# A change to a kernel

A Trainium2 kernel in raw Bass. Each change is traced through the code before it is run; then its result is given, and at the end why.

## The inputs

From the reference program:

~~~python
kernel_name = 'mk_decoder_postln_d1_seqx_r8_2cd312'
~~~

The reference program's inputs, by name, type and shape:

~~~text
x: float32 [16, 256, 128]
ctx_768: float32 [16, 64, 96]
mask_BxS_bk0: bool [16, 256]
L0_attn_Wq: float32 [128, 128]
L0_attn_bq: float32 [128]
L0_attn_Wk: float32 [128, 128]
L0_attn_bk: float32 [128]
L0_attn_Wv: float32 [128, 128]
L0_attn_bv: float32 [128]
L0_attn_gamma: float32 [128]
L0_attn_beta: float32 [128]
L0_xattn_Wq: float32 [128, 128]
L0_xattn_Wkv: float32 [256, 96]
L0_ffn_ln1_w: float32 [2, 128]
L0_ffn_ln1_b: float32 [2, 128]
L0_ffn_ln2_w: float32 [2, 128]
L0_ffn_ln2_b: float32 [2, 128]
L0_ffn_wq: float32 [2, 128, 128]
L0_ffn_wk: float32 [2, 128, 128]
L0_ffn_wv: float32 [2, 128, 128]
L0_ffn_wo: float32 [2, 128, 128]
L0_ffn_bq: float32 [2, 128]
L0_ffn_bk: float32 [2, 128]
L0_ffn_bv: float32 [2, 128]
L0_ffn_bo: float32 [2, 128]
L0_ffn_gate_w: float32 [2, 128, 8]
L0_ffn_gate_b: float32 [2, 8]
L0_ffn_e_w1: float32 [2, 8, 128, 512]
L0_ffn_e_b1: float32 [2, 8, 512]
L0_ffn_e_w2: float32 [2, 8, 512, 128]
L0_ffn_e_b2: float32 [2, 8, 128]
~~~

## The kernel

This version passes the check below. Parts that the changes do not touch are left out, as marked.

~~~python
from contextlib import ExitStack
import numpy as np
import concourse.bass as bass
from concourse import mybir
ALU = mybir.AluOpType
ACT = mybir.ActivationFunctionType
AX = mybir.AxisListType
F32 = mybir.dt.float32
F32R = mybir.dt.float32r
U8 = mybir.dt.uint8
U32 = mybir.dt.uint32
P = 128
B = 16
T = 256
NT = T // P
C = 128
H = 16
DH = C // H
S4 = 4
TC = 64
CC = 96
E = 8
FF = 512
FC = FF // P
K2 = 2
TILES = (K2 * B * T + E * (T - 1)) // T
BIAS_ROWS = (("a_bk", C), ("a_bv", C), ("l0_bv", C), ("l0_bo", C), ("l1_bv", C), ("l1_bo", C), ("m0_b2", E * C))
M0_B2 = sum(width for _, width in BIAS_ROWS[:-1])
WIN = 3
HROWS = WIN * DH
MROW = S4 * HROWS
MREND = MROW + 8
PASSES = B // 2
SCALE = float(DH) ** -0.5
BIG = float(2 ** 32)
HIDE = -1.0e30
LANES = 3
RING = 12
class AT:
    fetch = -29
    prepare = -23
    normalise = -21
    transpose = -19
    project = -16
    split = -15
    spread = -14
    stack = -8
    values_in = {"self": 2, "ffn": 2, "ctx": 0}
ROUNDS = {"self": 12, "ffn": 12, "ctx": 4}
SLOTS = {"self": 12, "ffn": 12, "ctx": 7}
ATTEND = {"self": 17, "ffn": 17, "ctx": 10}
PV_LAG = 2
OUTPUT_SLOTS = {"self": 11, "ffn": 5, "ctx": 7}
PV_GROUPS = {"self": (1, 1, 1, 1, 2, 2, 3, 3, 3, 3, 4, 4), "ctx": (1, 1, 2, 2)}
PV_GROUPS["ffn"] = PV_GROUPS["self"]
SCORE_ROUNDS = [(s, t, u) for s in range(S4) for t, u in ((0, None), (1, 0), (1, 1))]
class Unit:
    def __init__(self, kind, wq, wk, wv, wo=None, bq=None, bk=None, bk2=None, bv2=None, bo2=None, ln_w=None, ln_b=None):
        self.kind, self.n, self.attend, self.groups = kind, ROUNDS[kind], ATTEND[kind], PV_GROUPS[kind]
        self.outputs = self.attend + self.n + PV_LAG
        self.wq, self.wk, self.wv, self.wo = wq, wk, wv, wo
        self.bq, self.bk, self.bk2, self.bv2, self.bo2 = bq, bk, bk2, bv2, bo2
        self.ln_w, self.ln_b = ln_w, ln_b
class Signal:
    def __init__(self, sem, units, per=1):
        self.sem, self.before, total = sem, [], 0
        for unit in units:
            self.before.append(total)
            total += per if isinstance(per, int) else per.get(unit.kind, 0)
    def at(self, g, n=1):
        return self.before[g] + n
class LaneSignal:
    def __init__(self, sems, units, per):
        self.sems, self.value, totals = sems, [], [0] * len(sems)
        for g, unit in enumerate(units):
            totals[g % len(sems)] += 16 * (per if isinstance(per, int) else per.get(unit.kind, 0))
            self.value.append(totals[g % len(sems)])
    def sem(self, g):
        return self.sems[g % len(self.sems)]
    def at(self, g):
        return self.value[g]
class Bank:
    def __init__(self, tensor):
        self.tensor, self.sem, self.value = tensor, None, 0
    def take(self, pe):
        if self.sem is not None:
            pe.wait_ge(self.sem, self.value)
    def until(self, sem, value):
        self.sem, self.value = sem, value
# ... lines 90 to 102 left out
def rest(slots):
    for _ in range(slots):
        yield
def decoder(nc, ins, out):
    top = ExitStack()
    with top:
        def semaphore(name):
            return top.enter_context(nc.semaphore(name))
        def const(name, shape, dtype=F32):
            return top.enter_context(nc.sbuf_tensor(name, shape, dtype))
        sem_setup_dma, sem_late_dma = semaphore("setup_loaded"), semaphore("late_weights_loaded")
        sem_setup, sem_setup_pool, sem_rows_cleared = (semaphore(n) for n in ("setup_step", "setup_pool_step", "rows_cleared"))
        banks = [top.enter_context(nc.psum_tensor(n, [P, 512], F32))
                 for n in ("scores0", "scores1", "scores2", "weights0", "weights1", "values", "tokens", "mixed")]
        score_banks, weight_banks, OB, tokens, mixed = banks[0:3], banks[3:5], banks[5], banks[6], banks[7]
        scratch_x2 = [nc.dram_tensor(f"scratch_x2_{n}", [PASSES, P, NT, C], F32).ap() for n in range(2)]
        scratch_a = [nc.dram_tensor(f"scratch_a_{n}", [PASSES, P, NT, C], F32).ap() for n in range(2)]
        scratch_b = [nc.dram_tensor(f"scratch_b_{n}", [PASSES, P, NT, C], F32).ap() for n in range(2)]
        scratch_x1 = nc.dram_tensor("scratch_x1", [B, P, NT, C], F32).ap()
        windows = [nc.dram_tensor(f"windows{n}", [S4, WIN, DH * S4, 2 * T], F32).ap() for n in range(2)]
        routed_rows = nc.dram_tensor("routed_rows", [E * B * T + T, C], F32).ap()
        expert_rows = nc.dram_tensor("expert_rows", [TILES * T, C], F32).ap()
# ... lines 125 to 131 left out
        pads = const("pads", [P, B, NT])
        keeps = const("keeps", [P, B, NT])
        keybias = const("keybias", [P, B, NT])
        ctxT = const("ctxT", [CC, B, 2, TC])
        K = [const(f"keys{n}", [P, H, T], F32R) for n in range(LANES)]
        Q = [const(f"queries{n}", [P, S4, T], F32R) for n in range(LANES)]
        V = [const(f"v{n}", [P, NT, H, 32]) for n in range(LANES)]
        VX = [const(f"ctx_v{n}", [P, H // 2, 32]) for n in range(LANES)]
        probs = const("probs", [P, RING, 512])
        W = const("parts", [P, 4, 2 * T], F32R)
        QK = const("queries_keys_taken", [P, 2 * T])
        srcT = [const(f"srcT{n}", [P, T]) for n in range(LANES)]
        keeprows = [const(f"keeprows{n}", [P, T], F32R) for n in range(2)]
        xin = [const(f"xin{n}", [P, NT, C]) for n in range(LANES)]
        resid = [const(f"resid{n}", [P, NT, C]) for n in range(LANES)]
        tok = [const(f"tok{n}", [P, NT, C]) for n in range(2)]
# ... lines 148 to 150 left out
        O = [const(f"o{n}", [P, 512]) for n in range(2)]
        AO = [const(f"ao{n}", [P, NT, C]) for n in range(2)]
# ... lines 153 to 227 left out
        pool_step = semaphore("pool_step")
        ones_row = const("ones_row", [1, P])
        def ones_against_maxima(dve, n, heads=S4):
            for a in range(heads):
                i = dve.tensor_scalar(K[n][MROW:MREND, 4 * a:4 * a + 4, :],
                                      max_rows[MROW:MREND, 0:1, None].to_broadcast([MREND - MROW, S4, T]),
                                      max_rows[MROW:MREND, 1 + a:2 + a], None, ALU.mult)
            return i
        setup_ctx = ExitStack()
        with setup_ctx, nc.Block() as block:
            hide_image = setup_ctx.enter_context(nc.sbuf_tensor("hide_image", [P, P], F32))
            max_row_part = setup_ctx.enter_context(nc.sbuf_tensor("max_row_part", [P, S4, 2], F32))
            @block.sync
            def _(sp):
                for dst, src in early:
                    sp.dma_start(dst, src).then_inc(sem_setup_dma, 16)
# ... lines 244 to 286 left out
            def _(dve):
                for n in range(LANES):
                    dve.memset(K[n][:].bitcast(F32), 0.0)
                dve.memset(ones2[:].bitcast(F32), 1.0)
                dve.memset(max_rows[:, 0:1], 1.0)
                dve.wait_ge(sem_setup_pool, 4)
                dve.tensor_copy(hide[:], hide_image[:])
                dve.tensor_copy(ident_r[:], ident[:])
                dve.tensor_reduce(max_rows[:, 1:1 + S4], max_row_part[:], AX.X, ALU.add).then_inc(sem_setup, 1)
                dve.wait_ge(sem_setup, 1)
        with nc.Block() as block:
            @block.sync
            def _(sp):
                sp.wait_ge(sem_setup, 3)
                sp.dma_start(row_parts[1:2, :].bitcast(F32), low_rows.bitcast(F32)).then_inc(sem_setup_dma, 16)
                sp.wait_ge(sem_setup_dma, 16 * (len(early) + 1))
# ... lines 303 to 316 left out
        units = [Unit("self", w["a_wq"], w["a_wk"], w["a_wv"], bq=w["a_bq"], bk2=w["a_bk_parts"], bv2=w["a_bv_parts"])] * B
# ... lines 318 to 323 left out
        for g, U in enumerate(units):
            at = first_slot[g - 1] + units[g - 1].n + (3 if units[g - 1].kind == "ctx" else 0) if g % (3 * B) else 0
            if g % (3 * B):
                last = units[g - 1]
                at = max(at, first_slot[g - 1] + last.attend + last.n - U.attend,
                         first_slot[g - 1] + last.outputs + OUTPUT_SLOTS[last.kind] - U.outputs - 2)
            if g % (3 * B) >= LANES:
                before = units[g - LANES]
                at = max(at, first_slot[g - LANES] + before.attend + before.n - 1 - AT.stack)
            first_slot.append(at)
        def signal(name, per=1):
            return Signal(semaphore(name), units, per)
        def transfers(name, lanes_of, per):
            return LaneSignal([semaphore(f"{name}{n}") for n in range(lanes_of)], units, per)
        fetched, resid_loaded, stored = transfers("fetched", LANES, 1), transfers("resid_loaded", LANES, 1), transfers("stored", 2, 1)
        windows_stored, stacked = transfers("windows_stored", 2, S4), transfers("stacked", LANES, S4 + 1)
        maxrows_placed = transfers("maxrows_placed", LANES, S4)
        tok_ready, transposed, src_ready = signal("tok_ready"), signal("transposed"), signal("src_ready")
        projected, qk_taken = signal("projected"), signal("qk_taken")
        high_ready, split_ready, high_copied = signal("high_ready"), signal("split_ready"), signal("high_copied")
        values_projected, values_taken = signal("values_projected"), signal("values_taken")
        scores_ready, max_taken = signal("scores_ready", ROUNDS), signal("max_taken", ROUNDS)
        maxparts_ready, maxT_ready, maxrows_taken = signal("maxparts_ready"), signal("maxT_ready"), signal("maxrows_taken")
        st_ready, exp_done = signal("st_ready", ROUNDS), signal("exp_done", ROUNDS)
        masked = signal("masked", {"self": 12, "ffn": 12})
        pv_done = signal("pv_done", {kind: groups[-1] for kind, groups in PV_GROUPS.items()})
        o_taken, oT_ready, ao_ready = signal("o_taken"), signal("oT_ready"), signal("ao_ready")
        aoT_ready, aoT_taken, y_ready = (signal(n, {"ffn": 1}) for n in ("aoT_ready", "aoT_taken", "y_ready"))
        res_ready = signal("res_ready")
        norm_var = {"pre": signal("pre_var", {"ffn": 1}), "post": signal("post_var", {"self": 1}),
                    "last": signal("last_var", {"self": 1, "ctx": 1})}
        norm_rstd = {"pre": signal("pre_rstd", {"ffn": 1}), "post": signal("post_rstd", {"self": 1}),
                     "last": signal("last_rstd", {"self": 1, "ctx": 1})}
        norm_var["route"], norm_rstd["route"] = signal("route_var", {"ffn": 1}), signal("route_rstd", {"ffn": 1})
        def by_sequence(name, lanes_of=0, per=1):
            if lanes_of:
                return LaneSignal([semaphore(f"{name}{n}") for n in range(lanes_of)], [None] * B, per)
            return Signal(semaphore(name), [None] * B, per)
        routed_ready, route_transposed, route_src = (by_sequence(n) for n in ("routed_ready", "route_transposed", "route_src"))
        logits_ready, gap_ready, gate_ready = (by_sequence(n) for n in ("route_logits_ready", "route_gap_ready", "route_gate_ready"))
        mask_ready, ranks_ready, ranks_taken = (by_sequence(n) for n in ("route_mask_ready", "route_ranks_ready", "route_ranks_taken"))
        slots_ready, scattered = by_sequence("slots_ready"), by_sequence("scattered", 2, NT * K2)
        gathered_ready, combined = by_sequence("gathered_ready", LANES, NT * K2), by_sequence("combined")
        combined_stored = by_sequence("combined_stored", 2)
        dve_step = semaphore("dve_step")
        dve_steps = [0]
        round_read = [pv_done.at(g, n) for g, U in enumerate(units) for n in U.groups]
        relaid = [stage * B + n for stage in (1, 2) for n in range(LANES)]
        keys_relaid = semaphore("keys_relaid")
        def ctx_keys(g):
            flat = K[g % LANES][:, 0:S4, :].rearrange("p h t -> p (h t)")
            return flat.rearrange("p (s a k) -> p s a k", s=S4, a=S4)
        def routes(g):
            return 2 * B <= g < 3 * B
        def step(instruction):
            dve_steps[0] += 1
            instruction.then_inc(dve_step, 1)
        def settle(dve):
            dve.wait_ge(dve_step, dve_steps[0])
        def source(g):
            seq, stage = g % B, g // B
            pair = (seq % 2, seq // 2)
            if stage == 0:
                return ins["x"][seq].rearrange("(n t) c -> t n c", t=P), None
            if stage == 1:
                return scratch_x1[seq], g - B
            if stage == 2:
                return scratch_x2[pair[0]][pair[1]], g - B
            return scratch_a[pair[0]][pair[1]], g - B
        def target(g):
            seq, stage = g % B, g // B
            if stage == 0:
                return scratch_x1[seq]
            return (scratch_x2 if stage == 1 else scratch_a)[seq % 2][seq // 2]
        def sp_fetch(sp, g):
            src, by = source(g)
            if g >= LANES:
                sp.wait_ge(tok_ready.sem, tok_ready.at(g - LANES))
            if g - LANES >= 3 * B:
                sp.wait_ge(combined_stored.sem(g % B - LANES), combined_stored.at(g % B - LANES))
            if by is not None:
                sp.wait_ge(stored.sem(by), stored.at(by))
            sp.dma_start(xin[g % LANES][:], src).then_inc(fetched.sem(g), 16)
            yield
        def sp_spread(sp, g):
            n = T + TC if units[g].kind == "ctx" else 2 * T
            sp.wait_ge(split_ready.sem, split_ready.at(g))
            sp.wait_ge(high_copied.sem, high_copied.at(g))
            if g >= 2:
                sp.wait_ge(stacked.sem(g - 2), stacked.at(g - 2))
            for a in range(S4):
                sp.dma_start(windows[g % 2][a].rearrange("w r t -> r w t")[:, :, 0:n],
                             W[32 * a:32 * a + 32, 0:WIN, 0:n].bitcast(F32)).then_inc(windows_stored.sem(g), 16)
            yield
        def sp_stack(sp, g):
            n = TC if units[g].kind == "ctx" else T
            sp.wait_ge(windows_stored.sem(g), windows_stored.at(g))
            if g >= LANES:
                sp.wait_ge(st_ready.sem, st_ready.at(g - LANES, units[g - LANES].n))
            if g in relaid:
                sp.wait_ge(keys_relaid, relaid.index(g) + 1)
            src = windows[g % 2].rearrange("a w (d s) t -> (a w d) s t", s=S4)
            sp.dma_start(Q[g % LANES][0:MROW].bitcast(F32), src[:, :, 0:T]).then_inc(stacked.sem(g), 16)
            for a in range(S4):
                rows = slice(a * HROWS, (a + 1) * HROWS)
                keys = ctx_keys(g)[rows, :, a, :] if units[g].kind == "ctx" else K[g % LANES][rows, S4 * a:S4 * a + S4, :]
                sp.dma_start(keys.bitcast(F32), src[rows, :, T:T + n]).then_inc(stacked.sem(g), 16)
            yield
        def sp_maxrows(sp, g):
            sp.wait_ge(maxrows_taken.sem, maxrows_taken.at(g))
            for s in range(S4):
                sp.dma_start(Q[g % LANES][MROW:MREND, s, :].bitcast(F32),
                             M8[g % 2][8 * s:8 * s + 8, :].bitcast(F32)).then_inc(maxrows_placed.sem(g), 16)
            yield
        def sp_resid(sp, g):
            src, by = source(g)
            if g >= LANES:
                sp.wait_ge(res_ready.sem, res_ready.at(g - LANES))
            if g >= 3 * B:
                src = scratch_b[g % 2][g % B // 2]
                sp.wait_ge(combined_stored.sem(g % B), combined_stored.at(g % B))
            sp.dma_start(resid[g % LANES][:], src).then_inc(resid_loaded.sem(g), 16)
            yield
        def sp_store(sp, g):
            sp.wait_ge(res_ready.sem, res_ready.at(g))
            sp.dma_start(target(g), res[g % 2][:]).then_inc(stored.sem(g), 16)
            yield
        def sp_combined(sp, g):
            q = g % B
            sp.wait_ge(combined.sem, combined.at(q))
            sp.dma_start(scratch_b[q % 2][q // 2], xin[g % LANES][:]).then_inc(combined_stored.sem(q), 16)
            yield
        def sp_clear(sp):
            rows = routed_rows[0:E * B * T].rearrange("(i p n) c -> i p (n c)", p=P, n=4)
            for n in range(E * B * T // 512):
                sp.dma_start(rows[n], zeros[:]).then_inc(sem_rows_cleared, 16)
                yield from rest(2)
            sp.dma_start(routed_rows[E * B * T:].rearrange("(p n) c -> p (n c)", n=NT), zeros[:, 0:T]).then_inc(sem_rows_cleared, 16)
            yield
        def sp_late(sp):
            for n, (dst, src) in enumerate(late):
                sp.dma_start(dst, src).then_inc(sem_late_dma, 16)
                yield
        def sp_stages(g):
            U, at = units[g], first_slot[g]
            combined = ((AT.prepare, 2, sp_combined),) if g >= 3 * B else ()
            return combined + ((AT.fetch, 2, sp_fetch), (AT.spread, 1, sp_spread), (AT.stack, 1, sp_stack),
                    (U.n + 2, 0, sp_maxrows), (U.attend + 2, 2, sp_resid), (U.outputs + OUTPUT_SLOTS[U.kind] + 1, 2, sp_store))
        def pe_transpose(pe, g):
            X, U = tokens, units[g]
            pe.wait_ge(tok_ready.sem, tok_ready.at(g))
            tokens_bank.take(pe)
            for t in range(NT):
                i = pe.transpose(X[:, t * P:(t + 1) * P], tok[g % 2][:, t, :], ident[:])
            if U.kind == "self":
                for t in range(NT):
                    i = pe.transpose(X[0:2, T + t * P:T + (t + 1) * P], keep2[g % 2][:, t, :], ident[:])
            i.then_inc(transposed.sem, 1)
            tokens_bank.until(src_ready.sem, src_ready.at(g))
            yield
        def pe_project(pe, g):
            X, U, src = tokens, units[g], srcT[g % LANES]
            pe.wait_ge(src_ready.sem, src_ready.at(g))
            tokens_bank.take(pe)
            pe.matmul(X[:, 0:T], U.wq[:], src[:], start=True, stop=True)
# ... lines 489 to 510 left out
        def pe_scores(pe, g):
            U, keys, queries = units[g], K[g % LANES], Q[g % LANES]
            pe.wait_ge(stacked.sem(g), stacked.at(g))
            for r in range(U.n):
                bank = score_banks[scores_ready.at(g, r) % 3]
# ... lines 516 to 536 left out
        def pe_maxima(pe, g):
            X = mixed
            pe.wait_ge(maxparts_ready.sem, maxparts_ready.at(g))
            mixed_bank.take(pe)
            for t in range(NT):
                i = pe.matmul(X[:, t * P:(t + 1) * P], maxparts[g % 2][:, t, :], ident_r[:], start=True, stop=True)
            i.then_inc(maxT_ready.sem, 1)
            mixed_bank.until(maxrows_taken.sem, maxrows_taken.at(g))
            yield
# ... lines 546 to 607 left out
        def pe_outputs(pe, g):
            X, U = mixed, units[g]
# ... lines 610 to 658 left out
        def pe_stages(g):
            U = units[g]
            route = ((U.outputs + 11, 3, pe_route),) if routes(g) else ()
            return route + ((AT.transpose, 3, pe_transpose), (AT.project, 3, pe_project), (AT.values_in[U.kind], 3, pe_values_in),
                    (0, 0, pe_scores), (U.n + 1, 2, pe_maxima), (U.attend, 1, pe_attend),
                    (U.attend + PV_LAG, 2, pe_values), (U.outputs + 1, 3, pe_outputs))
        def act_source(act, g):
            X, U = tokens, units[g]
            act.wait_ge(transposed.sem, transposed.at(g))
            if g >= LANES and U.kind != "ctx":
                act.wait_ge(values_projected.sem, values_projected.at(g - LANES))
            if U.kind == "self":
                act.copy(keeprows[g % 2][0:2, :], X[0:2, T:2 * T])
            if U.kind == "ffn":
                i = act.activation(srcT[g % LANES][:], X[:, 0:T], ACT.Identity, bias=U.ln_b[:], scale=U.ln_w[:])
            else:
                i = act.copy(srcT[g % LANES][:], X[:, 0:T])
            i.then_inc(src_ready.sem, 1)
            yield
        def act_project(act, g):
            X, U = tokens, units[g]
            act.wait_ge(projected.sem, projected.at(g))
            if g:
                act.wait_ge(split_ready.sem, split_ready.at(g - 1))
            func = ACT.Relu if U.kind == "self" else ACT.Identity
            if U.kind == "ctx":
                i = act.copy(QK[:, 0:T + TC], X[:, 0:T + TC])
            else:
                act.activation(QK[:, 0:T], X[:, 0:T], func, bias=U.bq[:])
                if U.kind == "self":
                    i = act.activation(QK[:, T:2 * T], X[:, T:2 * T], func)
                else:
                    i = act.activation(QK[:, T:2 * T], X[:, T:2 * T], func, bias=U.bk[:])
            i.then_inc(qk_taken.sem, 1)
            yield
        def act_values_in(act, g):
            X, U, lane = tokens, units[g], g % LANES
            act.wait_ge(values_projected.sem, values_projected.at(g))
# ... lines 697 to 710 left out
        def act_maxima(act, g):
            act.wait_ge(maxT_ready.sem, maxT_ready.at(g))
            if g >= 2:
                act.wait_ge(maxrows_placed.sem(g - 2), maxrows_placed.at(g - 2))
            act.copy(M8[g % 2][:], mixed[0:S4 * 8, 0:T]).then_inc(maxrows_taken.sem, 1)
            yield
# ... lines 717 to 729 left out
        def act_outputs(act, g):
            U = units[g]
# ... lines 732 to 742 left out
        def act_route(act, g):
            q = g % B
            act.wait_ge(route_transposed.sem, route_transposed.at(q))
            if q:
                act.wait_ge(logits_ready.sem, logits_ready.at(q - 1))
            act.activation(routedT[:], tokens[:, 0:T], ACT.Identity, bias=w["m0_lnb"][:], scale=w["m0_lnw"][:]).then_inc(route_src.sem, 1)
            yield from rest(5)
            act.wait_ge(gap_ready.sem, gap_ready.at(q))
            act.activation(route_tanh[:, q], route_diff[:], ACT.Tanh, scale=0.5).then_inc(gate_ready.sem, 1)
            yield
        def act_stages(g):
            U = units[g]
            route = ((U.outputs + 12, 1, act_route),) if routes(g) else ()
            return route + ((AT.transpose, 1, act_source), (AT.project, 1, act_project), (AT.values_in[U.kind], 1, act_values_in),
                    (U.n + 1, 1, act_maxima), (U.attend, 0, act_attend), (U.outputs - 1, 1, act_outputs))
        def norm_begin(dve, which, g, z, eps, weight=None):
            stats, meanvar, vareps, rstd = norms[which]
            for t in range(NT):
                i = dve.bn_stats(stats[:, t, :], z[:, t, :])
            step(i)
            stats_done = dve_steps[0]
            yield
            dve.wait_ge(dve_step, stats_done)
            for t in range(NT):
                i = dve.bn_aggr(meanvar[:, t, :], stats[:, t, :])
            step(i)
            settle(dve)
            dve.tensor_scalar(vareps[:], meanvar[:, :, 1], eps, None, ALU.add).then_inc(norm_var[which].sem, 1)
            yield
            if weight is not None:
                for t in range(NT):
                    i = dve.scalar_tensor_tensor(normed[:, t, :], z[:, t, :], meanvar[:, t, 0:1], weight[:],
                                                 ALU.subtract, ALU.mult)
                step(i)
        def norm_end(dve, which, g, z, to):
            stats, meanvar, vareps, rstd = norms[which]
            dve.wait_ge(norm_rstd[which].sem, norm_rstd[which].at(g))
            for t in range(NT):
                i = dve.tensor_scalar(to[:, t, :], z[:, t, :], meanvar[:, t, 0:1], rstd[:, t:t + 1],
                                      ALU.subtract, ALU.mult)
            return i
        def dve_relay(dve, g):
# ... lines 785 to 788 left out
            settle(dve)
            if units[g].kind == "ctx":
                for a in range(S4):
                    i = dve.tensor_scalar(ctx_keys(g)[MROW:MREND, :, a, :],
                                          max_rows[MROW:MREND, 0:1, None].to_broadcast([MREND - MROW, S4, TC]),
                                          max_rows[MROW:MREND, 1 + a:2 + a], None, ALU.mult)
            else:
                i = ones_against_maxima(dve, n, 1)
            i.then_inc(keys_relaid, 1)
            yield
        def dve_prepare(dve, g):
            U, x, seq = units[g], xin[g % LANES], g % B
            dve.wait_ge(fetched.sem(g), fetched.at(g))
            if g >= 3 * B:
                dve.wait_ge(gathered_ready.sem(seq), gathered_ready.at(seq))
                for k in range(K2):
                    for t in range(NT):
                        i = dve.scalar_tensor_tensor(x[:, t, :], gathered[g % LANES][:, t, k, :], gates[:, seq, t, k:k + 1],
                                                     x[:, t, :], ALU.mult, ALU.add)
                    if k == 0:
                        step(i)
                        settle(dve)
                i.then_inc(combined.sem, 1)
                yield
                dve.wait_ge(combined.sem, combined.at(seq))
            if U.kind == "ffn":
                yield from norm_begin(dve, "pre", g, x, 1e-5)
            if U.kind == "self":
                step(dve.tensor_reduce(sums[:], x[:], AX.X, ALU.add))
                settle(dve)
                step(dve.tensor_scalar(gone[:], sums[:], 0.0, None, ALU.is_equal))
                settle(dve)
                if g >= 2:
                    dve.wait_ge(transposed.sem, transposed.at(g - 2))
                dve.tensor_scalar(keybias[:, seq], gone[:], -BIG, None, ALU.mult)
                dve.tensor_scalar(keep2[g % 2][:], gone[:, :, None].to_broadcast([P, NT, 2]), -1.0, 1.0, ALU.mult, ALU.add)
                step(dve.tensor_scalar(keeps[:, seq], gone[:], -1.0, 1.0, ALU.mult, ALU.add))
            yield from rest(1 if U.kind == "ffn" else 2)
            if g >= 2:
                dve.wait_ge(transposed.sem, transposed.at(g - 2))
            if U.kind == "ffn":
                i = norm_end(dve, "pre", g, x, tok[g % 2])
            else:
                settle(dve)
                keep = keeps if U.kind == "self" else pads
                for t in range(NT):
                    i = dve.tensor_scalar(tok[g % 2][:, t, :], x[:, t, :], keep[:, seq, t:t + 1], None, ALU.mult)
            i.then_inc(tok_ready.sem, 1)
            yield
        def dve_split(dve, g):
            U = units[g]
            dve.wait_ge(qk_taken.sem, qk_taken.at(g))
            if g:
                dve.wait_ge(windows_stored.sem(g - 1), windows_stored.at(g - 1))
            flat = W[:].rearrange("p w t -> p (w t)")
            n = T + TC if U.kind == "ctx" else 2 * T
            dve.tensor_copy(W[:, 0, 0:n], QK[:, 0:n]).then_inc(high_ready.sem, 1)
            yield
            dve.wait_ge(high_ready.sem, high_ready.at(g))
            if U.kind == "ctx":
                dve.tensor_tensor(W[:, 1, 0:T], QK[:, 0:T], W[:, 0, 0:T].bitcast(F32), ALU.subtract)
                i = dve.tensor_tensor(W[:, 2, T:n], QK[:, T:n], W[:, 0, T:n].bitcast(F32), ALU.subtract)
            else:
                low = flat[:, 2 * T:].rearrange("p (x y) -> p x y", x=2)[:, :, 0:T]
                i = dve.tensor_tensor(low, QK[:].rearrange("p (x t) -> p x t", x=2),
                                      W[:, 0].bitcast(F32).rearrange("p (x t) -> p x t", x=2), ALU.subtract)
            i.then_inc(split_ready.sem, 1)
            yield
        def dve_scores(dve, g):
# ... lines 858 to 995 left out
        def dve_stages(g):
            U = units[g]
            relay = ((AT.stack, 0, dve_relay),) if g in relaid else ()
            if routes(g):
                relay += ((U.outputs + 6, 2, dve_route),)
            return relay + ((AT.prepare - (1 if g >= 3 * B else 0), 2, dve_prepare), (AT.split, 1, dve_split), (0, 0, dve_scores),
                    (U.outputs + 1, 2, dve_outputs))
        def pool_attend(pool, g):
            U = units[g]
            for r in range(U.n):
                n = st_ready.at(g, r)
                pool.wait_ge(exp_done.sem, n + 1)
                heads, width = (2, T) if r % 6 < 4 else (4, P)
                block = probs[:, n % RING].rearrange("p (h q) -> p h q", h=heads)[:, :, 0:P]
                pool.affine_select(out=block, in_=block, compare_op=ALU.is_ge, fill=0.0, base=0,
                                   pattern=[[0, heads], [1, P]], channel_multiplier=-1).then_inc(masked.sem, 1)
                yield
        def pool_copy_high(pool, g):
            n = T + TC if units[g].kind == "ctx" else 2 * T
            pool.wait_ge(high_ready.sem, high_ready.at(g))
            pool.tensor_copy(W[:, 1, T:n], W[:, 0, T:n].bitcast(F32))
            pool.tensor_copy(W[:, 2, 0:T], W[:, 0, 0:T].bitcast(F32)).then_inc(high_copied.sem, 1)
            yield
        def pool_norm(pool, which, g):
            stats, meanvar, vareps, rstd = norms[which]
            pool.wait_ge(norm_var[which].sem, norm_var[which].at(g))
            pool.tensor_tensor(rstd[:], vareps[:], minus_half[:], ALU.pow).then_inc(norm_rstd[which].sem, 1)
            yield
        def pool_pre(pool, g):
            yield from pool_norm(pool, "pre", g)
        def pool_post(pool, g):
            yield from pool_norm(pool, "post", g)
        def pool_last(pool, g):
            yield from pool_norm(pool, "last", g)
        def pool_route(pool, g):
            q, (stats, meanvar, vareps, rstd) = g % B, norms["route"]
            yield from pool_norm(pool, "route", g)
            pool.wait_ge(norm_rstd["route"].sem, norm_rstd["route"].at(g))
            if q >= 2:
                pool.wait_ge(scattered.sem(q - 2), scattered.at(q - 2))
# ... lines 1036 to 1049 left out
        def pool_gather(pool, g):
            q = g % B
            if q >= LANES:
                pool.wait_ge(combined.sem, combined.at(q - LANES))
            for t in range(NT):
                for k in range(K2):
                    pool.indirect_dma_start(gathered[g % LANES][:, t, k, :], None, expert_rows[:, :],
                                            bass.IndirectOffsetOnAxis(ap=y_index[:, q, t, k:k + 1], axis=0)).then_inc(gathered_ready.sem(q), 16)
                    yield
        def pool_stages(g):
            U = units[g]
            side = ()
            if routes(g):
                side = ((U.outputs + 7, 1, pool_route),)
            if g >= 3 * B:
                side = ((AT.fetch, 1, pool_gather),)
            if U.kind == "ctx":
                return ((AT.split, 1, pool_copy_high), (U.outputs + 5, 1, pool_last))
            if U.kind == "ffn":
                return side + ((AT.prepare + 1, 1, pool_pre), (AT.split, 1, pool_copy_high), (U.attend, 0, pool_attend))
            return ((AT.split, 1, pool_copy_high), (U.attend, 0, pool_attend), (U.outputs + 5, 1, pool_post),
                    (U.outputs + 9, 1, pool_last))
        def attention(items, extra=()):
            def emit(eng, stages, more=()):
                interleave([(first_slot[g] + at, rank, stage(eng, g)) for g in items for at, rank, stage in stages(g)] + list(more))
            with nc.Block() as block:
                @block.sync
                def _(sp):
                    emit(sp, sp_stages, [(0, 3, stage(sp)) for stage in extra])
                    for g in items[-2:]:
                        sp.wait_ge(stored.sem(g), stored.at(g))
                    sp.wait_ge(sem_late_dma, 16 * len(late))
                @block.tensor
                def _(pe):
                    emit(pe, pe_stages)
                @block.scalar
                def _(act):
                    emit(act, act_stages)
                @block.vector
                def _(dve):
                    emit(dve, dve_stages)
                @block.gpsimd
                def _(pool):
                    emit(pool, pool_stages)
        tokens_bank, mixed_bank = Bank(tokens), Bank(mixed)
        attention(range(3 * B), extra=[sp_late, sp_clear])
        def token_experts():
            WEIGHTS = 6
# ... lines 1098 to 1100 left out
            def signal(name, per=1):
                return Signal(semaphore("tile_" + name), one, per)
            def transfers(name, lanes_of, per=1):
                return LaneSignal([semaphore(f"tile_{name}{n}") for n in range(lanes_of)], one, per)
# ... lines 1105 to 1107 left out
            table_step, table_ready = semaphore("table_step"), semaphore("table_ready")
# ... lines 1109 to 1130 left out
            def sp_rows(sp, j):
                b = sp.value_load(tile_place[0:1, j:j + 1], min_val=0, max_val=E * B)
                if j >= LANES:
                    sp.wait_ge(transposed.sem, transposed.at(j - LANES))
                sp.dma_start(xin[j % LANES][:].rearrange("p n c -> p (n c)"),
                             blocks[bass.ds(b, 1)].rearrange("o p f -> p (o f)")).then_inc(rows_loaded.sem(j), 16)
                yield
            def sp_weights(sp, j):
                lane = j % WEIGHTS
                e = sp.value_load(tile_expert[0:1, j:j + 1], min_val=0, max_val=E - 1)
                if j >= WEIGHTS:
                    sp.wait_ge(y_taken.sem, y_taken.at(j - WEIGHTS))
                sp.dma_start(hidden_w[lane], ins["m0_w1"][bass.ds(e, 1)].rearrange("o p f -> p (o f)")).then_inc(weights_loaded.sem(j), 16)
                sp.dma_start(hidden_b[lane], ins["m0_b1"][:, bass.ds(e, 1), :].rearrange("p o c -> p (o c)")).then_inc(weights_loaded.sem(j), 16)
                sp.dma_start(out_w[lane], ins["m0_w2"][bass.ds(e, 1)].rearrange("o p c n -> p (o c) n")).then_inc(weights_loaded.sem(j), 16)
                sp.dma_start(out_b[lane], biases_out[bass.ds(e, 1)].to_broadcast([P, C])).then_inc(weights_loaded.sem(j), 16)
                yield
            def sp_store(sp, j):
                sp.wait_ge(y_taken.sem, y_taken.at(j))
                sp.dma_start(results[j], y_of[j % LANES]).then_inc(stored.sem(j), 16)
                yield
            def pe_rows(pe, j):
                bank = token_banks[j % 2]
                pe.wait_ge(rows_loaded.sem(j), rows_loaded.at(j))
                if j >= 2:
                    pe.wait_ge(src_ready.sem, src_ready.at(j - 2))
                for t in range(NT):
                    i = pe.transpose(bank[:, t * P:(t + 1) * P], xin[j % LANES][:, t, :], ident[:])
                i.then_inc(transposed.sem, 1)
                yield
            def pe_hidden(pe, j):
                pe.wait_ge(src_ready.sem, src_ready.at(j))
                pe.wait_ge(weights_loaded.sem(j), weights_loaded.at(j))
                for half in range(2):
# ... lines 1165 to 1186 left out
            def act_rows(act, j):
                act.wait_ge(transposed.sem, transposed.at(j))
                if j >= LANES:
                    act.wait_ge(hidden_ready.sem, hidden_ready.at(j - LANES, 2))
                act.activation(srcT[j % LANES][:], token_banks[j % 2][:, 0:T], ACT.Identity, bias=lnb[:], scale=lnw[:]).then_inc(src_ready.sem, 1)
                yield
            def act_hidden(act, j):
                if j >= LANES:
                    act.wait_ge(y_ready.sem, y_ready.at(j - LANES))
                for half in range(2):
                    n = hidden_ready.at(j, half)
                    act.wait_ge(hidden_ready.sem, n + 1)
                    for k in range(2):
                        c = 2 * half + k
                        i = act.activation(hidden_of[j % LANES][:, c, :], hidden_banks[n % 3][:, k * T:(k + 1) * T], ACT.Gelu,
                                           bias=hidden_b[j % WEIGHTS][:, c:c + 1])
                    i.then_inc(gelu_done.sem, 1)
                    yield
            def dve_out(dve, j):
                dve.wait_ge(y_ready.sem, y_ready.at(j))
                if j >= LANES:
                    dve.wait_ge(stored.sem(j - LANES), stored.at(j - LANES))
                dve.tensor_tensor(y_of[j % LANES].rearrange("p (t c) -> p t c", t=NT),
                                  y_banks[j % 2][:, 0:NT * C].rearrange("p (t c) -> p t c", t=NT),
                                  out_b[j % WEIGHTS][:, None, :].to_broadcast([P, NT, C]), ALU.add).then_inc(y_taken.sem, 1)
                yield
            def dve_table(dve):
                n = 0
                def done(instruction):
                    nonlocal n
                    n += 1
                    instruction.then_inc(table_step, 1)
                    dve.wait_ge(table_step, n)
# ... lines 1220 to 1246 left out
            def emit(eng, *stages):
                interleave([(2 * j + at, rank, stage(eng, j)) for j in range(TILES) for at, rank, stage in stages])
            with nc.Block() as block:
                @block.sync
                def _(sp):
                    for q in range(B - 2, B):
                        sp.wait_ge(scattered.sem(q), scattered.at(q))
                    sp.wait_ge(table_ready, 1)
                    emit(sp, (-9, 0, sp_rows), (-8, 1, sp_weights), (7, 2, sp_store))
                    for j in range(TILES - LANES, TILES):
                        sp.wait_ge(stored.sem(j), stored.at(j))
                @block.tensor
                def _(pe):
                    emit(pe, (-4, 2, pe_rows), (0, 0, pe_hidden), (3, 1, pe_out))
                @block.scalar
                def _(act):
                    emit(act, (-3, 1, act_rows), (0, 0, act_hidden))
                @block.vector
                def _(dve):
                    dve_table(dve)
                    emit(dve, (5, 0, dve_out))
        token_experts()
        attention(range(3 * B, 4 * B))
        def sequence_experts():
# ... lines 1271 to 1273 left out
            def signal(name, per=1):
                return Signal(semaphore("expert_" + name), one, per)
            def transfers(name, lanes_of, per):
                return LaneSignal([semaphore(f"expert_{name}{n}") for n in range(lanes_of)], one, per)
# ... lines 1278 to 1294 left out
            logits, top, index = logits_rows, top_rows, index_rows
            def sp_fetch(sp, q):
                if q >= LANES:
                    sp.wait_ge(tok_ready.sem, tok_ready.at(q - LANES))
                sp.dma_start(xin[q % LANES][:], scratch_a[q % 2][q // 2]).then_inc(fetched.sem(q), 16)
                yield
            def sp_base(sp, q):
                if q >= LANES:
                    sp.wait_ge(base_ready.sem, base_ready.at(q - LANES))
                sp.dma_start(x_kept[q % LANES][:], scratch_a[q % 2][q // 2]).then_inc(base_loaded.sem(q), 16)
                sp.dma_start(x2_kept[q % LANES], scratch_x2[q % 2][q // 2]).then_inc(base_loaded.sem(q), 16)
                yield
# ... lines 1307 to 1320 left out
            def sp_store(sp, q):
                sp.wait_ge(res_ready.sem, res_ready.at(q))
                sp.dma_start(out[q].rearrange("(n t) c -> t n c", t=P), res[q % 2][:]).then_inc(stored.sem(q), 16)
                yield
            def pe_gate(pe, q):
                pe.wait_ge(tok_ready.sem, tok_ready.at(q))
                if q:
                    pe.wait_ge(src_ready.sem, src_ready.at(q - 1))
                for t in range(NT):
                    i = pe.transpose(tokens[:, t * P:(t + 1) * P], tok[q % 2][:, t, :], ident[:])
                i.then_inc(transposed.sem, 1)
                yield
                pe.wait_ge(src_ready.sem, src_ready.at(q))
                if q:
                    pe.wait_ge(cw_ready.sem, cw_ready.at(q - 1))
# ... lines 1336 to 1367 left out
            def act_gate(act, q):
                act.wait_ge(transposed.sem, transposed.at(q))
                if q >= LANES:
                    act.wait_ge(hidden_ready.sem, hidden_ready.at(q - LANES, 2 * K2))
                if q >= 2:
                    act.wait_ge(logits_ready.sem, logits_ready.at(q - 2))
                act.activation(srcT[q % LANES][:], tokens[:, 0:T], ACT.Identity, bias=lnb[:], scale=lnw[:],
                               accum_out=hsum[q % 2][:]).then_inc(src_ready.sem, 1)
                yield from rest(2)
                act.wait_ge(diff_ready.sem, diff_ready.at(q))
                act.activation(tanh[q % 2][:], diff[q % 2][:], ACT.Tanh, scale=0.5).then_inc(weights_ready.sem, 1)
                yield
# ... lines 1380 to 1393 left out
            def norm_stats(dve, which, z):
                stats, meanvar, vareps, rstd = norms[which]
                for t in range(NT):
                    i = dve.bn_stats(stats[:, t, :], z[:, t, :])
                step(i)
            def norm_var_of(dve, which, since, done):
                stats, meanvar, vareps, rstd = norms[which]
                dve.wait_ge(dve_step, since)
                for t in range(NT):
                    i = dve.bn_aggr(meanvar[:, t, :], stats[:, t, :])
                step(i)
                settle(dve)
                dve.tensor_scalar(vareps[:], meanvar[:, :, 1], 1e-5, None, ALU.add).then_inc(done.sem, 1)
            def norm_apply(dve, which, z, to):
                stats, meanvar, vareps, rstd = norms[which]
                for t in range(NT):
                    i = dve.tensor_scalar(to[:, t, :], z[:, t, :], meanvar[:, t, 0:1], rstd[:, t:t + 1],
                                          ALU.subtract, ALU.mult)
                return i
            def dve_gate(dve, q):
                lane, two = q % LANES, q % 2
                dve.wait_ge(fetched.sem(q), fetched.at(q))
                norm_stats(dve, "pre", xin[lane])
                since = dve_steps[0]
# ... lines 1418 to 1421 left out
                if q >= 2:
                    dve.wait_ge(transposed.sem, transposed.at(q - 2))
                norm_apply(dve, "pre", xin[lane], tok[two]).then_inc(tok_ready.sem, 1)
                yield from rest(2)
                dve.wait_ge(logits_ready.sem, logits_ready.at(q))
# ... lines 1427 to 1440 left out
                dve.tensor_scalar(halves[two][:, 0:1], tanh[two][:], 0.5, 0.5, ALU.mult, ALU.add)
                dve.tensor_scalar(halves[two][:, 1:2], tanh[two][:], -0.5, 0.5, ALU.mult, ALU.add).then_inc(halves_ready.sem, 1)
                yield
                dve.wait_ge(spread_ready.sem, spread_ready.at(q))
# ... lines 1445 to 1470 left out
            def pool_rstd(pool, which, var, rstd_of, q):
                stats, meanvar, vareps, rstd = norms[which]
                pool.wait_ge(var.sem, var.at(q))
                pool.tensor_tensor(rstd[:], vareps[:], minus_half[:], ALU.pow).then_inc(rstd_of.sem, 1)
            def pool_first(pool, q):
                pool_rstd(pool, "pre", first_var, first_rstd, q)
                yield
            def pool_last(pool, q):
                pool_rstd(pool, "last", last_var, last_rstd, q)
                yield
            def pool_base(pool, q):
# ... lines 1482 to 1488 left out
                for e in range(K2):
                    pool.tensor_scalar(out_b[lane][:, e], out_b[lane][:, e], cw2[lane][:, e:e + 1], None, ALU.mult).then_inc(pool_step, 1)
                for e in range(K2):
                    pool.wait_ge(pool_step, 4 * q + 3 + e)
# ... lines 1493 to 1495 left out
            def emit(eng, *stages):
                interleave([(4 * q + at, rank, stage(eng, q)) for q in range(B) for at, rank, stage in stages])
            with nc.Block() as block:
                @block.sync
                def _(sp):
                    emit(sp, (-14, 1, sp_fetch), (-5, 0, sp_weights), (-1, 1, sp_base), (12, 2, sp_store))
                    for q in range(B - 2, B):
                        sp.wait_ge(stored.sem(q), stored.at(q))
                @block.tensor
                def _(pe):
                    emit(pe, (0, 0, pe_hidden), (3, 1, pe_out), (-8, 2, pe_gate))
                @block.scalar
                def _(act):
                    emit(act, (0, 0, act_hidden), (-8, 1, act_gate))
                @block.vector
                def _(dve):
                    emit(dve, (4, 0, dve_out), (-12, 1, dve_gate))
                @block.gpsimd
                def _(pool):
                    emit(pool, (-11, 0, pool_first), (8, 0, pool_last), (2, 1, pool_base))
        sequence_experts()
def _by_lane(a):
    return a.reshape(a.shape[:-1] + (S4, S4, DH)).swapaxes(-3, -2).swapaxes(-2, -1).reshape(a.shape)
# ... lines 1519 to 1548 left out
def kernel(**inputs):
    import concourse.bacc as _bacc
    from concourse.bass_utils import run_bass_kernel_spmd as _run
    arrays = _layout({k: np.asarray(v) for k, v in inputs.items()})
    nc = _bacc.Bacc("TRN2", target_bir_lowering=False, num_devices=1)
    ins = {k: nc.dram_tensor(f"in_{k}", a.shape, mybir.dt.from_np(a.dtype), kind="ExternalInput").ap()
           for k, a in arrays.items()}
    out = nc.dram_tensor("out", (B, T, C), F32, kind="ExternalOutput").ap()
    decoder(nc, ins, out)
    r = _run(nc, [{f"in_{k}": a for k, a in arrays.items()}], core_ids=[0])
    return r.results[0]["out"]
~~~

## The check

Each version is built for the chip and then run in the instruction-level simulator with its race detector on. The run must end, and the outputs must be finite and agree with the reference within bounds. A version can fail by a data race, a semaphore race, a deadlock, NaN or inf, wrong values, a read of memory that it has not written, or a refusal by the build. The simulator fills memory that was never written with NaN and refuses most reads of bytes that still belong to an earlier tile.

## Change 1, to the kernel above

~~~diff
--- before.py
+++ after.py
@@ -338,7 +338,8 @@
         fetched, resid_loaded, stored = transfers("fetched", LANES, 1), transfers("resid_loaded", LANES, 1), transfers("stored", 2, 1)
         windows_stored, stacked = transfers("windows_stored", 2, S4), transfers("stacked", LANES, S4 + 1)
         maxrows_placed = transfers("maxrows_placed", LANES, S4)
-        tok_ready, transposed, src_ready = signal("tok_ready"), signal("transposed"), signal("src_ready")
+        tok_by_dve, tok_by_pool = signal("tok_by_dve", {"self": 1, "ffn": 1}), signal("tok_by_pool", {"ctx": 1})
+        transposed, src_ready = signal("transposed"), signal("src_ready")
         projected, qk_taken = signal("projected"), signal("qk_taken")
         high_ready, split_ready, high_copied = signal("high_ready"), signal("split_ready"), signal("high_copied")
         values_projected, values_taken = signal("values_projected"), signal("values_taken")
@@ -364,6 +365,9 @@
         mask_ready, ranks_ready, ranks_taken = (by_sequence(n) for n in ("route_mask_ready", "route_ranks_ready", "route_ranks_taken"))
         slots_ready, scattered = by_sequence("slots_ready"), by_sequence("scattered", 2, NT * K2)
         gathered_ready, combined = by_sequence("gathered_ready", LANES, NT * K2), by_sequence("combined")
+        def tok_ready(g):
+            made = tok_by_pool if units[g].kind == "ctx" else tok_by_dve
+            return made.sem, made.at(g)
         combined_stored = by_sequence("combined_stored", 2)
         dve_step = semaphore("dve_step")
         dve_steps = [0]
@@ -398,7 +402,7 @@
         def sp_fetch(sp, g):
             src, by = source(g)
             if g >= LANES:
-                sp.wait_ge(tok_ready.sem, tok_ready.at(g - LANES))
+                sp.wait_ge(*tok_ready(g - LANES))
             if g - LANES >= 3 * B:
                 sp.wait_ge(combined_stored.sem(g % B - LANES), combined_stored.at(g % B - LANES))
             if by is not None:
@@ -467,11 +471,12 @@
         def sp_stages(g):
             U, at = units[g], first_slot[g]
             combined = ((AT.prepare, 2, sp_combined),) if g >= 3 * B else ()
-            return combined + ((AT.fetch, 2, sp_fetch), (AT.spread, 1, sp_spread), (AT.stack, 1, sp_stack),
+            spread = () if U.kind == "ctx" else ((AT.spread, 1, sp_spread),)
+            return combined + spread + ((AT.fetch - (6 if U.kind == "ctx" else 0), 2, sp_fetch), (AT.stack, 1, sp_stack),
                     (U.n + 2, 0, sp_maxrows), (U.attend + 2, 2, sp_resid), (U.outputs + OUTPUT_SLOTS[U.kind] + 1, 2, sp_store))
         def pe_transpose(pe, g):
             X, U = tokens, units[g]
-            pe.wait_ge(tok_ready.sem, tok_ready.at(g))
+            pe.wait_ge(*tok_ready(g))
             tokens_bank.take(pe)
             for t in range(NT):
                 i = pe.transpose(X[:, t * P:(t + 1) * P], tok[g % 2][:, t, :], ident[:])
@@ -675,6 +680,16 @@
                 i = act.copy(srcT[g % LANES][:], X[:, 0:T])
             i.then_inc(src_ready.sem, 1)
             yield
+        def act_spread(act, g):
+            n = T + TC if units[g].kind == "ctx" else 2 * T
+            act.wait_ge(split_ready.sem, split_ready.at(g))
+            act.wait_ge(high_copied.sem, high_copied.at(g))
+            if g >= 2:
+                act.wait_ge(stacked.sem(g - 2), stacked.at(g - 2))
+            for a in range(S4):
+                act.dma_start(windows[g % 2][a].rearrange("w r t -> r w t")[:, :, 0:n],
+                             W[32 * a:32 * a + 32, 0:WIN, 0:n].bitcast(F32)).then_inc(windows_stored.sem(g), 16)
+            yield
         def act_project(act, g):
             X, U = tokens, units[g]
             act.wait_ge(projected.sem, projected.at(g))
@@ -753,7 +768,8 @@
         def act_stages(g):
             U = units[g]
             route = ((U.outputs + 12, 1, act_route),) if routes(g) else ()
-            return route + ((AT.transpose, 1, act_source), (AT.project, 1, act_project), (AT.values_in[U.kind], 1, act_values_in),
+            spread = ((AT.spread + 1, 2, act_spread),) if U.kind == "ctx" else ()
+            return route + spread + ((AT.transpose, 1, act_source), (AT.project, 1, act_project), (AT.values_in[U.kind], 1, act_values_in),
                     (U.n + 1, 1, act_maxima), (U.attend, 0, act_attend), (U.outputs - 1, 1, act_outputs))
         def norm_begin(dve, which, g, z, eps, weight=None):
             stats, meanvar, vareps, rstd = norms[which]
@@ -798,6 +814,8 @@
             yield
         def dve_prepare(dve, g):
             U, x, seq = units[g], xin[g % LANES], g % B
+            if U.kind == "ctx":
+                return
             dve.wait_ge(fetched.sem(g), fetched.at(g))
             if g >= 3 * B:
                 dve.wait_ge(gathered_ready.sem(seq), gathered_ready.at(seq))
@@ -830,10 +848,9 @@
                 i = norm_end(dve, "pre", g, x, tok[g % 2])
             else:
                 settle(dve)
-                keep = keeps if U.kind == "self" else pads
                 for t in range(NT):
-                    i = dve.tensor_scalar(tok[g % 2][:, t, :], x[:, t, :], keep[:, seq, t:t + 1], None, ALU.mult)
-            i.then_inc(tok_ready.sem, 1)
+                    i = dve.tensor_scalar(tok[g % 2][:, t, :], x[:, t, :], keeps[:, seq, t:t + 1], None, ALU.mult)
+            i.then_inc(tok_by_dve.sem, 1)
             yield
         def dve_split(dve, g):
             U = units[g]
@@ -1010,6 +1027,15 @@
                 pool.affine_select(out=block, in_=block, compare_op=ALU.is_ge, fill=0.0, base=0,
                                    pattern=[[0, heads], [1, P]], channel_multiplier=-1).then_inc(masked.sem, 1)
                 yield
+        def pool_prepare(pool, g):
+            x, seq = xin[g % LANES], g % B
+            pool.wait_ge(fetched.sem(g), fetched.at(g))
+            if g >= 2:
+                pool.wait_ge(transposed.sem, transposed.at(g - 2))
+            for t in range(NT):
+                i = pool.tensor_scalar(tok[g % 2][:, t, :], x[:, t, :], pads[:, seq, t:t + 1], None, ALU.mult)
+            i.then_inc(tok_by_pool.sem, 1)
+            yield
         def pool_copy_high(pool, g):
             n = T + TC if units[g].kind == "ctx" else 2 * T
             pool.wait_ge(high_ready.sem, high_ready.at(g))
@@ -1064,7 +1090,7 @@
             if g >= 3 * B:
                 side = ((AT.fetch, 1, pool_gather),)
             if U.kind == "ctx":
-                return ((AT.split, 1, pool_copy_high), (U.outputs + 5, 1, pool_last))
+                return ((AT.normalise - 6, 1, pool_prepare), (AT.split, 1, pool_copy_high), (U.outputs + 5, 1, pool_last))
             if U.kind == "ffn":
                 return side + ((AT.prepare + 1, 1, pool_pre), (AT.split, 1, pool_copy_high), (U.attend, 0, pool_attend))
             return ((AT.split, 1, pool_copy_high), (U.attend, 0, pool_attend), (U.outputs + 5, 1, pool_post),
~~~

### Trace

1. The diff, hunk by hunk.
 - Signals: `tok_ready` becomes `tok_by_dve` (self, ffn) and `tok_by_pool` (ctx), one semaphore more.
 - Helper: `tok_ready(g)` returns a (sem, value) pair.
 - `sp_fetch` and `pe_transpose`: wait through the helper.
 - `sp_stages`: ctx loses `sp_spread`, and its fetch moves from -29 to -35.
 - `act_spread`: new; the same four DMAs W to `windows[g % 2]`, issued from ACT, at slot -13, rank 2, for ctx.
 - `dve_prepare`: returns at once for ctx; self uses `keeps` and increments `tok_by_dve`.
 - `pool_prepare`: new; writes `tok[g % 2]` from `xin[g % 3]` and `pads`, at slot -27 for ctx.

2. Which g are ctx? Stage 0 is `[Unit("self"...)] * B`. `routes(g)` covers 32 to 47, and the route signals are keyed on "ffn". The line that builds stage 1 is left out, but `scratch_x1` feeds it and the +3 gap for ctx fits g = 16 to 31. Stage 3 has `pool_gather` placed ahead of the kind test, so it is ffn.

3. Signal counts. `tok_by_dve.at(0)` = 1, `at(15)` = 16, `at(32)` = 17, `at(47)` = 32, `at(48)` = 33, `at(63)` = 48. DVE makes one increment per self or ffn unit, in order, so each value is reached by its own unit. `tok_by_pool.at(16)` = 1, `at(31)` = 16, with one Pool increment per ctx unit. `sp_fetch(18)` takes DVE value 16 (unit 15), `sp_fetch(19)` Pool value 1, `sp_fetch(34)` Pool value 16 (unit 31), `sp_fetch(35)` DVE value 17. Each semaphore has a single incrementing engine, so no wait is met by a foreign increment.

4. Does any printed line still use `tok_ready.sem` of the outer scope? `sp_fetch`, `pe_gate` and `dve_gate` in `sequence_experts` do, indexed by q from 0 to 15 beside a local `signal`. Those definitions lie in left-out lines next to `fetched` and `transposed`, which are indexed the same way. The count by q fits only a per-sequence signal, so the name is local there.

5. `tok` hazards. `pool_prepare(16)` writes tok[0]; its last reader is `pe_transpose(14)`, and `pool.wait_ge(transposed.sem, transposed.at(g - 2))` covers it; the DVE write of unit 14 precedes that through PE's wait. `pool_prepare(17)` waits on transposed(15), and 31 on 29. On the way back, `dve_prepare(32)` waits on transposed(30) before `norm_end`, and 33 on 31. Two Pool instructions write the two t halves and only the last carries the increment. Can the first half still be unfinished? Each Q7 core runs its own share in order, and the Trainium skill's GPSIMD page gives completion as every core's writes having landed; core k finishes its share of t=0 before it starts t=1. Nor does the second instruction read what the first wrote, so the warning about cross-core reads does not bite.

6. `xin` hazards. `pool.wait_ge(fetched.sem(g), fetched.at(g))` precedes the read. The overwrite by `sp_fetch(g+3)` waits for the `tok_by_pool` value of g, which comes after both reads. The lane semaphore `fetched1` at g=16 cannot be raised by fetch 19 early, since 19 waits for unit 16's tok.

7. `pads` on Pool. DVE read `pads` in the same block with no extra wait, so whatever writes it finishes before the attention block begins; the printed SP setup waits for all `early` loads. The operand is a [P,1] fp32 pointer scalar in SBUF; `pool_base` already issues `pool.tensor_scalar` with such a scalar and `ALU.mult`. No PSUM is touched by Pool. Legal.

8. `act_spread`. W is read after `split_ready(g)` (DVE low parts, behind the high part) and `high_copied(g)` (Pool). The next writer of W, `dve_split(g+1)`, waits `windows_stored(g)`. `pool_copy_high(g+1)` waits high_ready(g+1), after that. The DRAM buffer `windows[0]` at g=16 was last read by stack(14), and `act.wait_ge(stacked.sem(g - 2), ...)` covers that. Back on SP, `sp_spread(32)` waits stacked(30).

9. Mixed issuers on `windows_stored0`: could SP's increments of unit 14 and ACT's of 16 be in flight together? stacked(14) follows SP's wait on windows_stored(14), all 64 counts, so unit 14 is finished. Likewise 30 before 32. `sp_stack(g)` waits the full total. ACT may issue plain DMA (HWDGE), with no cast, since both sides are F32.

10. Slots for deadlock. Let F be first_slot[15]. Unit 16: the candidates are F+12, F+17+12-10 = F+19, F+31+11-16-2 = F+24 and the lane term F-24+36 = F+12, so F+24. The ctx spacing is 7, and the lane term is 21 per three. Unit 31 is at G = F+129, unit 32 at G+7.
 - fetch(16) at F-11 waits tok(13), DVE about F-45, and stored(0), long past.
 - pool_prepare(16) at F-3 waits the fetch at F-11 and transposed(14) at F-31.
 - pool_prepare(18) at F+11 waits transposed(16) at F+5 and fetch(18) at F+3, which waits tok(15) near F-21.
 - Steady state: prepare at s-27, fetch at s-35, transposed(g-2) at s-33, fetch's tok(g-3) at s-48.
 - Last: fetch(31) at G-35 = F+94 waits stored(15) at F+43.
 Every new Pool edge points to a lower slot.

11. ACT's new stall. `act_spread(16)` at F+11 waits DVE split at F+10 and Pool copy at F+9. Pool before F+9 holds `pool_attend(14)` (F+5 on), which waits exp of the same round from ACT at slots F+5 to F+9, ahead of F+11 on ACT. stacked(14) is at F-20. In steady state split is at s-14, copy at s-15, stacked(g-2) at s-22, all below s-13. `sp_stack(g)` at s-8 follows s-13. `dve_split(g)` at s-15 waits act_spread(g-1) at s-20. No cycle is visible.

12. Waits removed from DVE for ctx: `fetched`, `transposed.at(g-2)`, and one `settle`. The first two guarded only xin and tok. Did a left-out DVE reader lean on the `settle`? `dve_outputs` is not printed; printed norm code does its own `wait_ge(dve_step, ...)`. Nothing shown leans on it. PE formerly learnt of DVE progress through tok_ready; the printed banks carry their own waits (`tokens_bank`, `mixed_bank`).

13. The empty generator: `dve_prepare` still contains yields, so a ctx call ends at the first advance. `interleave` is left out, but every stage ends with the same StopIteration. Equal (slot, rank) entries already occur for self on SP (-29 and +19, spacing 12, both rank 2), so new ties are no novelty.

14. Values: the ctx product x * pads is unchanged, as is self with `keeps`. The change takes one more semaphore of the 256 on the core, of which some are reserved.

15. Weighing: no fault was found. The riskiest new access is the ACT DMA reading W and writing `windows`, closed by the three waits of `act_spread` and by `dve_split`'s wait on `windows_stored`. The remaining doubt is the unseen `dve_outputs` and `interleave`. The forecast is a pass.

Verdict before the run: it passes the check (chance of passing: 84 in 100).

### Result

The version passed the check.

## Why change 1 passed

A near version failed with a data race:

~~~text
RaceCondition: Single-core race (core 0)
READ(tok0) without proper synchronization with prior op WRITE(tok0) which is DVE instruction #688, but this READ is only synchronized with DVE instructions through #682.
Prior Instruction I-10893 : DVE TensorScalarPtr wait:S[dve_step]>=179 out=[dt.float32@tok0_set:[[256, 128], [1, 128]]] in=[dt.float32@xin1_set:[[256, 128], [1, 128]], dt.float32@keeps_set:[[32, 128], [1, 1]]] op0=AluOpType.mult reverse0=False op1=AluOpType.bypass reverse1=False apply_transpose=False is_tensor_scalar_addr=False is_scalar_tensor_tensor=False is_tensor_tensor_scan=False negate_second_output=False 
[cut]
~~~

From that version to this one:

~~~diff
--- before.py
+++ after.py
@@ -779,6 +779,4 @@
             stats_done = dve_steps[0]
             yield
-            if U.kind == "ctx":
-                return
             dve.wait_ge(dve_step, stats_done)
             for t in range(NT):
@@ -817,4 +815,6 @@
         def dve_prepare(dve, g):
             U, x, seq = units[g], xin[g % LANES], g % B
+            if U.kind == "ctx":
+                return
             dve.wait_ge(fetched.sem(g), fetched.at(g))
             if g >= 3 * B:
~~~

The easiest break was `tok[g % 2]` getting two writers. PE's `pe.wait_ge(*tok_ready(g))` waits only on `tok_by_pool` for a ctx unit, so nothing would order a DVE write of the same tile against the transpose. The early `if U.kind == "ctx":` / `return` in `dve_prepare` keeps DVE out, and keeps `tok_by_dve` at one increment per self or ffn unit.

In the near version that test stood in `norm_begin`, which has no `U` of its own. The printed loop `for g, U in enumerate(units)` likely leaves the last unit there, an ffn, so the test never fires. In any case `dve_prepare` calls `norm_begin` only for an ffn unit, and a `return` there ends only `norm_begin`, so `dve_prepare` ran for ctx units too. The message fits: a DVE write from `xin1` and `keeps` into `tok0`, after a `dve_step` wait that matches `settle(dve)`. An even unit with remainder 1 by three, of kind ctx, is first 16; the reader is likely `pe_transpose(16)`, synchronized through DVE #682 while the write is #688. `keeps` would also have been the wrong factor, and the extra increments would let ffn waits pass early (not run).

The deciding rule is the message's: a read must be ordered after each earlier write of its bytes. `act_spread` is ordered by its three waits.

On a chip. No chip run of this version is shown, and a pass in the simulator leaves that open.

The trace in hindsight. Steps 3 and 5 decided it: one increment per self or ffn unit on `tok_by_dve`, and Pool as the only writer of `tok` for ctx units. Neither dwelt on the return that guarantees both, though step 1 lists it; step 15 ranked `act_spread` as the riskiest access instead.

Steps 2, 4, 7 and 13 leaned on left-out lines: the kinds of the units, the local `tok_ready` in `sequence_experts`, the writer of `pads`, and `interleave`. The pass settles those for the checker, along with step 12's doubt about `dve_outputs` and the dropped `settle`.

To carry over. When a tile's production moves to another engine for some units, check that the old producer's early exit sits in that producer and tests that unit's own kind, because readers now wait only on the new engine's semaphore.
